# A change to a kernel

A Trainium2 kernel in raw Bass. Each change is traced through the code before it is run; then its result is given, and at the end why.

## The inputs

The reference program's inputs, by name, type and shape:

~~~text
x: float32 [32, 32, 128]
ctx_1024: float32 [32, 257, 128]
L0_xattn_wq: float32 [128, 128]
L0_xattn_bq: float32 [128]
L0_xattn_wk: float32 [128, 128]
L0_xattn_bk: float32 [128]
L0_xattn_wv: float32 [128, 128]
L0_xattn_bv: float32 [128]
L0_xattn_wo: float32 [128, 128]
L0_xattn_bo: float32 [128]
L0_attn_WA: float32 [128, 128]
L0_attn_WB: float32 [128, 128]
L0_attn_WAf: float32 [128, 128]
L0_attn_WBf: float32 [128, 128]
L0_attn_w1: float32 [1, 128]
L0_attn_w2: float32 [1, 128]
L0_attn_b: float32 [1]
L0_attn_Wc: float32 [1, 128]
L0_ffn_gate_kernel: float32 [128, 8]
L0_ffn_w0: float32 [8, 128, 512]
L0_ffn_w1: float32 [8, 128, 512]
L0_ffn_wo: float32 [8, 512, 128]
~~~

## The kernel

This version passes the check below. Parts that the changes do not touch are left out, as marked.

~~~python
from contextlib import ExitStack
import concourse.bass as bass
from concourse import mybir
F32 = mybir.dt.float32
BF16 = mybir.dt.bfloat16
I32 = mybir.dt.int32
U32 = mybir.dt.uint32
ALU = mybir.AluOpType
ACT = mybir.ActivationFunctionType
AX = mybir.AxisListType
B, SQ, D = 32, 32, 128
SKV = 257
KEYS = 256
H, HD = 16, 8
G, J = 4, 4
TOK = B * SQ
NT = TOK // 128
BPT = 128 // SQ
E, F, FC = 8, 512, 4
HALF = TOK // 2
TOPK = 2
SLOT_TILES = (TOPK * TOK + E * 127) // 128
SLOT_BUFS = 4
ROW = D + 2
EPS = 1e-5
Q_SCALE = float(HD) ** -0.5
W_Q, W_K, W_V, W_O, W_B, W_BF = (slice(n * D, (n + 1) * D) for n in range(6))
V_BQ, V_BK, V_W1, V_W2, V_B = (slice(n, n + 1) for n in range(5))
def build(nc, x, ctx_keys, ctx_last, weights, vectors, rows, gate, w01, wo, out):
    with ExitStack() as stack:
        def sb(name, shape, dt=F32):
            return stack.enter_context(nc.sbuf_tensor(name, shape, dt))
        def sem(name):
            return stack.enter_context(nc.semaphore(name))
        x_tok = sb("x_tok", [128, NT, D])
        x1_tok = sb("x1_tok", [128, NT, D])
        x2_tok = sb("x2_tok", [128, NT, D])
        w_sb = sb("w_sb", [128, 6 * D])
        vec_sb = sb("vec_sb", [128, 5])
        row_sb = sb("row_sb", [128, 2, D])
        gate_sb = sb("gate_sb", [128, E])
        last_sb = sb("last_sb", [128, B])
        last_rep = sb("last_rep", [128, B, SQ])
        ident = sb("ident", [128, 128])
        head_mask = sb("head_mask", [128, H])
        expert_no = sb("expert_no", [128, E])
        norm_tok = sb("norm_tok", [128, NT, D])
        norm_ft = sb("norm_ft", [128, TOK])
        stats = sb("stats", [128, NT, 6])
        mean_var = sb("mean_var", [128, NT, 2])
        var_eps = sb("var_eps", [128, NT])
        minus_half = sb("minus_half", [128, NT])
        rstd = sb("rstd", [128, NT])
        q_ft = sb("q_ft", [128, TOK])
        k_last = sb("k_last", [128, B])
        v_last = sb("v_last", [128, NT, D])
        ctx_sb = [sb(f"ctx_sb{n}", [128, KEYS]) for n in range(BPT)]
        k_sb = [sb(f"k_sb{n}", [128, SKV]) for n in range(2)]
        v_sb = [sb(f"v_sb{n}", [128, 2, D]) for n in range(2)]
        qbd_sb = [sb(f"qbd_sb{n}", [128, H, SQ]) for n in range(2)]
        neg_max = [sb(f"neg_max{n}", [128, G]) for n in range(2)]
        p_sb = [sb(f"p_sb{n}", [128, G, SKV]) for n in range(2)]
        pt_sb = [sb(f"pt_sb{n}", [128, 2, G * 128]) for n in range(2)]
        sum_last = sb("sum_last", [128, 2, B, G])
        sum_last_tok = sb("sum_last_tok", [128, 2, NT, H])
        r_sum = sb("r_sum", [128, NT, H])
# ... lines 67 to 79 left out
        before = sb("before", [128, 128], BF16)
# ... lines 81 to 106 left out
        table = nc.dram_tensor("table", (SLOT_TILES * 128, ROW), F32).ap()
        bank = [stack.enter_context(nc.psum_tensor(f"bank{n}", [128, 512], F32)) for n in range(8)]
        s_bank = bank[0:4]
        pt_bank = bank[4:6]
        kv_bank = bank[6]
        o_bank = bank[7]
        x_in, w_in, vec_in, row_in, gate_in, last_in = (
            sem(n) for n in ("x_in", "w_in", "vec_in", "row_in", "gate_in", "last_in"))
        ctx_in = [sem(f"ctx_in{n}") for n in range(BPT)]
        expert_in, table_cleared, rows_scattered, out_started = (
            sem(n) for n in ("expert_in", "table_cleared", "rows_scattered", "out_started"))
        slot_in = [sem(f"slot_in{n}") for n in range(SLOT_BUFS)]
        out_done = sem("out_done")
        kv_done, k_ready, k_last_ready, v_ready, qbd_ready = (
            sem(n) for n in ("kv_done", "k_ready", "k_last_ready", "v_ready", "qbd_ready"))
        scores_done, max_ready, probs_ready, pt_done, pt0_ready, pt1_ready = (
            sem(n) for n in ("scores_done", "max_ready", "probs_ready", "pt_done", "pt0_ready", "pt1_ready"))
        last_kept, pv_done, o_taken = (sem(n) for n in ("last_kept", "pv_done", "o_taken"))
        slot_turned, slot_ft_ready, gate_half_done, up_half_done, silu_ready, hid_ready = (
            sem(n) for n in ("slot_turned", "slot_ft_ready", "gate_half_done", "up_half_done",
                             "silu_ready", "hid_ready"))
        meta_kept = sem("meta_kept")
        hid_turned, hid_ft_ready, y_done, y_ready = (
            sem(n) for n in ("hid_turned", "hid_ft_ready", "y_done", "y_ready"))
# ... lines 131 to 135 left out
        pre_done, q_ready, v_last_ready, kl_ready = (
            sem(n) for n in ("pre_done", "q_ready", "v_last_ready", "kl_ready"))
# ... lines 138 to 145 left out
        block = stack.enter_context(nc.Block())
        def tile(t):
            return slice(t * 128, (t + 1) * 128)
        def slot_loads(s):
            return 16 * (s // SLOT_BUFS + 1)
        @block.sync
        def _(sp):
            sp.dma_start(x_tok[:], x.rearrange("(t p) d -> p t d", p=128)).then_inc(x_in, 16)
            sp.dma_start(w_sb[:], weights).then_inc(w_in, 16)
            sp.dma_start(vec_sb[:], vectors).then_inc(vec_in, 16)
            sp.dma_start(last_sb[:], ctx_last).then_inc(last_in, 16)
            for k in range(BPT):
# ... lines 158 to 161 left out
            sp.dma_start(table.rearrange("(s p) r -> p s r", p=128),
                         empty_row[:].unsqueeze(1).to_broadcast([128, SLOT_TILES, ROW])).then_inc(table_cleared, 16)
            sp.dma_start(w01_sb[:, 0, :, :], w01[0]).then_inc(expert_in, 16)
            sp.dma_start(wo_sb[:, 0, :, :], wo[0]).then_inc(expert_in, 16)
            with sp.Fori(1, B // BPT) as i:
                for k in range(BPT):
                    sp.wait_ge(kv_done, BPT * i + (k - BPT + 1))
                    sp.dma_start(ctx_sb[k][:], ctx_keys[:, BPT * i + k, :]).then_inc(ctx_in[k], 16)
                sp.dma_start(w01_sb[:, bass.ds(i, 1), :, :].rearrange("p e m f -> p (e m f)"),
                             w01[bass.ds(i, 1)].rearrange("e p m f -> p (e m f)")).then_inc(expert_in, 16)
                sp.dma_start(wo_sb[:, bass.ds(i, 1), :, :].rearrange("p e c d -> p (e c d)"),
                             wo[bass.ds(i, 1)].rearrange("e p c d -> p (e c d)")).then_inc(expert_in, 16)
            sp.wait_ge(x2_ready, 1)
            sp.dma_start(out.rearrange("(t p) d -> p t d", p=128), x2_tok[:]).then_inc(out_started, 16)
            sp.wait_ge(rows_scattered, 16 * TOPK * NT)
            for s in range(SLOT_TILES):
                if s >= SLOT_BUFS:
                    sp.wait_ge(slot_turned, s - SLOT_BUFS + 1)
                    sp.wait_ge(meta_kept, s - SLOT_BUFS + 1)
                sp.dma_start(slot_sb[s % SLOT_BUFS][:], table[tile(s), :]).then_inc(slot_in[s % SLOT_BUFS], 16)
            sp.wait_ge(out_done, 16 * SLOT_TILES)
        @block.gpsimd
        def _(pool):
            steps = [0]
            def own(ins):
                steps[0] += 1
                ins.then_inc(pool_step, 1)
                pool.wait_ge(pool_step, steps[0])
            def inverse_root(nth):
                pool.wait_ge(var_ready, nth)
                pool.tensor_tensor(rstd[:], var_eps[:], minus_half[:], ALU.pow).then_inc(rstd_ready, 1)
            own(pool.memset(minus_half[:], -0.5))
            inverse_root(1)
            own(pool.memset(ident[:], 0.0))
            pool.affine_select(out=ident[:], in_=ident[:], compare_op=ALU.not_equal, fill=1.0, base=0,
                               pattern=[[-1, 128]], channel_multiplier=1).then_inc(consts_ready, 1)
            own(pool.memset(head_mask[:], 1.0))
            own(pool.affine_select(out=head_mask[:], in_=head_mask[:], compare_op=ALU.is_ge, fill=0.0,
                                   base=0, pattern=[[-HD, H]], channel_multiplier=1))
            own(pool.affine_select(out=head_mask[:], in_=head_mask[:], compare_op=ALU.is_ge, fill=0.0,
                                   base=HD - 1, pattern=[[HD, H]], channel_multiplier=-1))
            pool.wait_ge(last_in, 16)
            pool.tensor_copy(last_rep[:], last_sb[:].unsqueeze(2).to_broadcast([128, B, SQ])
                             ).then_inc(last_rep_ready, 1)
            pool.iota(expert_no[:], [[1, E]], base=0, channel_multiplier=0,
                      allow_small_or_imprecise_dtypes=True).then_inc(consts_ready, 1)
            own(pool.memset(empty_row[:], 0.0))
            pool.memset(empty_row[:, D + 1:ROW], float(TOK)).then_inc(empty_ready, 1)
            pool.iota(rows_tok[:, :, :, D + 1], [[128, NT], [0, TOPK]], base=0, channel_multiplier=1,
                      allow_small_or_imprecise_dtypes=True).then_inc(consts_ready, 1)
            pool.iota(tile_starts[:], [[128, E]], base=0, channel_multiplier=0,
                      allow_small_or_imprecise_dtypes=True).then_inc(consts_ready, 1)
            pool.iota(tile_no[:], [[1, SLOT_TILES]], base=0, channel_multiplier=0,
                      allow_small_or_imprecise_dtypes=True).then_inc(consts_ready, 1)
            pool.memset(ones[:], 1.0).then_inc(consts_ready, 1)
            own(pool.memset(before[:], 1.0))
            own(pool.memset(expert_before[:], 1.0))
            pool.affine_select(out=before[:], in_=before[:], compare_op=ALU.is_gt, fill=0.0, base=0,
                               pattern=[[1, 128]], channel_multiplier=-1).then_inc(consts_ready, 1)
            pool.affine_select(out=expert_before[:], in_=expert_before[:], compare_op=ALU.is_gt, fill=0.0,
                               base=0, pattern=[[1, E], [-1, E]], channel_multiplier=0).then_inc(consts_ready, 1)
            pool.wait_ge(q_ready, 1)
            pool.wait_ge(kl_ready, 1)
            def batch(i, k, first=False):
                p = k % 2
                if not (first and k < 2):
                    pool.wait_ge(scores_done, G * BPT * i + G * (k - 1))
                pool.tensor_copy(k_sb[p][:, KEYS:SKV], k_last[:, bass.ds(BPT * i + k, 1)]
                                 ).then_inc(k_last_ready, 1)
                q = q_ft[:, bass.ds(SQ * BPT * i + SQ * k, SQ)].unsqueeze(1).to_broadcast([128, H, SQ])
                m = head_mask[:].unsqueeze(2).to_broadcast([128, H, SQ])
                pool.tensor_tensor(qbd_sb[p][:], q, m, ALU.mult).then_inc(qbd_ready, 1)
            def keep_last(i, k):
                pool.wait_ge(probs_ready, G * BPT * i + G * (k + 1))
                pool.tensor_copy(sum_last[:, 1, bass.ds(BPT * i + k, 1), :].rearrange("p a g -> p (a g)"),
                                 p_sb[k % 2][:, :, KEYS]).then_inc(last_kept, 1)
            batch(0, 0, True)
            batch(0, 1, True)
            for k in range(2, BPT):
                batch(0, k, True)
                keep_last(0, k - 2)
            with pool.Fori(1, B // BPT) as i:
                for k in range(BPT):
                    batch(i, k)
                    if k < 2:
# ... lines 247 to 253 left out
            pool.tensor_tensor(x1_tok[:], x_tok[:], row_sb[:, 1, :].unsqueeze(1).to_broadcast([128, NT, D]),
                               ALU.add).then_inc(xbo_ready, 1)
            inverse_root(2)
            u = norm_ft[:].rearrange("p (b q) -> p b q", q=SQ)
            pool.wait_ge(norm_ft_ready, 4)
            pool.tensor_copy(xf_ft[:, :, 0:1], u[:, :, 0:1]).then_inc(edges_ready, 1)
            pool.tensor_copy(xb_ft[:, :, SQ - 1:SQ], u[:, :, SQ - 1:SQ]).then_inc(edges_ready, 1)
            inverse_root(3)
            pool.wait_ge(normed, 3)
# ... lines 263 to 273 left out
            for s in range(SLOT_TILES):
# ... lines 275 to 279 left out
                pool.indirect_dma_start(
                    out, bass.IndirectOffsetOnAxis(y_tok[s % 2][:], 0), y_sb[s % 2][:], None,
                    bounds_check=last_token, oob_is_err=False, compute_op=ALU.add).then_inc(out_done, 16)
        @block.scalar
        def _(act):
            act.wait_ge(vec_in, 16)
            act.wait_ge(pre_done, 2)
            act.activation(k_last[:], kv_bank[:, 0:B], ACT.Identity, bias=vec_sb[:, V_BK]).then_inc(kl_ready, 1)
            for n in range(2):
                act.activation(v_last[:, 4 * n:4 * n + 4, :].rearrange("p t d -> p (t d)"), bank[2 + n][:],
                               ACT.Copy).then_inc(v_last_ready, 1)
            def keys_values(i, k, first=False):
                act.wait_ge(kv_done, BPT * i + (k + 1))
                if not (first and k < 2):
                    act.wait_ge(scores_done, G * BPT * i + G * (k - 1))
                act.activation(k_sb[k % 2][:, 0:KEYS], kv_bank[:, 0:KEYS], ACT.Identity,
                               bias=vec_sb[:, V_BK]).then_inc(k_ready, 1)
                if not (first and k < 2):
                    act.wait_ge(pv_done, BPT * i + (k - 1))
                act.activation(v_sb[k % 2][:].rearrange("p t d -> p (t d)"), kv_bank[:, KEYS:512],
                               ACT.Copy).then_inc(v_ready, 1)
            def softmax(i, k, first=False):
                p = k % 2
                if not (first and k < 2):
                    act.wait_ge(pt_done, 2 * BPT * i + 2 * (k - 1))
                    act.wait_ge(last_kept, BPT * i + (k - 1))
                for g in range(G):
                    act.wait_ge(max_ready, G * BPT * i + (G * k + g + 1))
                    act.activation(p_sb[p][:, g, :], s_bank[g][:, 0:SKV], ACT.Exp, bias=neg_max[p][:, g:g + 1],
                                   accum_out=sum_last[:, 0, bass.ds(BPT * i + k, 1), g]
                                   ).then_inc(probs_ready, 1)
            def turned(i, k, first=False):
                act.wait_ge(pt_done, 2 * BPT * i + 2 * (k + 1))
                if not (first and k < 2):
                    act.wait_ge(pv_done, BPT * i + (k - 1))
                act.activation(pt_sb[k % 2][:, 1, :], pt_bank[1][:], ACT.Copy).then_inc(pt1_ready, 1)
            def group(i, first=False, last=False):
                for k in range(BPT):
                    if first and k == 0:
                        keys_values(i, 0, True)
                    softmax(i, k, first)
                    if not (last and k == BPT - 1):
                        keys_values(i if k < BPT - 1 else i + 1, (k + 1) % BPT, first and k < BPT - 1)
                    turned(i, k, first)
            group(0, first=True)
            with act.Fori(1, B // BPT - 1) as i:
                group(i)
            group(B // BPT - 1, last=True)
            for n in range(2):
                act.wait_ge(att_turned, n + 1)
                act.activation(att_ft[:, n * HALF:(n + 1) * HALF], bank[4 + n][:], ACT.Copy).then_inc(att_ft_ready, 1)
            act.wait_ge(norm_turned, 4)
            act.activation(norm_ft[:, HALF:TOK], bank[5][:], ACT.Copy).then_inc(norm_ft_ready, 1)
            for n in range(2):
                act.wait_ge(mix_done, n + 1)
# ... lines 335 to 337 left out
            act.wait_ge(mix2_done, 1)
            act.activation(gamma[:], bank[6][:, 0:NT], ACT.Sigmoid, bias=vec_sb[:, V_B]).then_inc(gamma_ready, 1)
            act.wait_ge(norm_turned, 6)
            act.activation(norm_ft[:, HALF:TOK], bank[5][:], ACT.Copy).then_inc(norm_ft_ready, 1)
            act.wait_ge(top_ready, 1)
            for c in range(TOPK):
                act.activation(rows_tok[:, :, c, D], top_d[:], ACT.Sigmoid,
                               scale=1.0 - 2.0 * c).then_inc(top_w_ready, 1)
            def slot_features(s):
                act.wait_ge(slot_turned, s + 1)
                if s >= 2:
                    act.wait_ge(up_half_done, s - 1)
                act.activation(slot_ft[s % 2][:], bank[7][:, 0:128], ACT.Copy).then_inc(slot_ft_ready, 1)
# ... lines 351 to 359 left out
        def _(pe):
            def turn(src, dst_banks, count_sem):
                for n in range(2):
                    for t in range(4):
                        last = pe.transpose(dst_banks[n][:, tile(t)], src[:, 4 * n + t, :], ident[:])
                    last.then_inc(count_sem, 1)
# ... lines 366 to 369 left out
            for t in range(NT):
                last = pe.matmul(bank[2 + t // 4][:, tile(t % 4)],
                                 last_rep[:, BPT * t:BPT * (t + 1), :].rearrange("p b q -> p (b q)"),
                                 w_sb[:, W_V], start=True, stop=True)
            last.then_inc(pre_done, 2)
            pe.wait_ge(consts_ready, 1)
            pe.wait_ge(normed, 1)
            turn(norm_tok, bank[4:6], norm_turned)
            for n in range(2):
                pe.wait_ge(norm_ft_ready, n + 1)
                pe.matmul(bank[n][:], w_sb[:, W_Q], norm_ft[:, n * HALF:(n + 1) * HALF],
                          start=True, stop=True).then_inc(pre_done, 1)
            def keys_values(i, k, first=False):
                if first and k == 0:
                    pe.wait_ge(kl_ready, 1)
                else:
                    pe.wait_ge(k_ready, BPT * i + k)
                    pe.wait_ge(v_ready, BPT * i + k)
                pe.wait_ge(ctx_in[k], 16 * i + 16)
                pe.matmul(kv_bank[:, 0:KEYS], w_sb[:, W_K], ctx_sb[k][:], start=True, stop=True)
                for t in range(2):
                    last = pe.matmul(kv_bank[:, KEYS + 128 * t:KEYS + 128 * (t + 1)], ctx_sb[k][:, tile(t)],
                                     w_sb[:, W_V], start=True, stop=True)
                last.then_inc(kv_done, 1)
            def scores(i, k, first=False):
                pe.wait_ge(k_ready, BPT * i + (k + 1))
                pe.wait_ge(k_last_ready, BPT * i + (k + 1))
                pe.wait_ge(qbd_ready, BPT * i + (k + 1))
                for g in range(G):
                    if first and k == 0:
                        if g == 0:
                            pe.wait_ge(q_ready, 1)
                            pe.wait_ge(v_last_ready, 2)
                    else:
                        pe.wait_ge(probs_ready, G * BPT * i + (G * (k - 1) + g + 1))
                    pe.matmul(s_bank[g][:, 0:SKV],
                              qbd_sb[k % 2][:, J * g:J * (g + 1), :].rearrange("p h q -> p (h q)"),
                              k_sb[k % 2][:], start=True, stop=True).then_inc(scores_done, 1)
            def turn_probs(i, k, first=False):
                pe.wait_ge(probs_ready, G * BPT * i + G * (k + 1))
                for t in range(2):
                    if not (first and k == 0):
                        pe.wait_ge((pt0_ready, pt1_ready)[t], BPT * i + k)
                    for g in range(G):
                        last = pe.transpose(pt_bank[t][:, tile(g)], p_sb[k % 2][:, g, tile(t)], ident[:])
                    last.then_inc(pt_done, 1)
            def weigh_values(i, k, first=False):
                pe.wait_ge(v_ready, BPT * i + (k + 1))
                pe.wait_ge(pt0_ready, BPT * i + (k + 1))
                pe.wait_ge(pt1_ready, BPT * i + (k + 1))
                if not (first and k == 0):
                    pe.wait_ge(o_taken, BPT * i + k)
                for g in range(G):
                    for t in range(2):
                        last = pe.matmul(o_bank[:, tile(g)], pt_sb[k % 2][:, t, tile(g)], v_sb[k % 2][:, t, :],
                                         start=(t == 0), stop=(t == 1))
                last.then_inc(pv_done, 1)
            def group(i, first=False, last=False):
                for k in range(BPT):
                    more = not (last and k == BPT - 1)
                    after = (i, k + 1) if k < BPT - 1 else (i + 1, 0)
                    turn_probs(i, k, first)
                    if more:
                        scores(*after)
                    weigh_values(i, k, first)
                    if more and not (last and k == BPT - 2):
                        keys_values(*((i, k + 2) if k < BPT - 2 else (i + 1, k - 2)))
            keys_values(0, 0, True)
            scores(0, 0, True)
            keys_values(0, 1)
            group(0, first=True)
            with pe.Fori(1, B // BPT - 1) as i:
                group(i)
            group(B // BPT - 1, last=True)
            pe.wait_ge(att_ready, 1)
            turn(att_tok, bank[4:6], att_turned)
# ... lines 446 to 454 left out
            for m in range(2):
                for n in range(2):
                    pe.matmul(bank[2 * m + n][:], w_sb[:, (W_B, W_BF)[m]], norm_ft[:, n * HALF:(n + 1) * HALF],
                              start=True, stop=True).then_inc(mix_done, 1)
            pe.wait_ge(xf_ready, 2)
            pe.wait_ge(s_ready, 1)
# ... lines 461 to 491 left out
            def turn_slots(s):
                pe.wait_ge(slot_in[s % SLOT_BUFS], slot_loads(s))
                if s >= 1:
                    pe.wait_ge(slot_ft_ready, s)
                pe.transpose(bank[7][:, 0:128], slot_sb[s % SLOT_BUFS][:, 0:D], ident[:]).then_inc(slot_turned, 1)
            def half_hidden(s, m):
                if m == 0:
                    pe.wait_ge(slot_ft_ready, s + 1)
                if s >= 2:
                    pe.wait_ge((silu_ready, hid_ready)[m], s - 1)
                pe.matmul(bank[2 * m + s % 2][:], slot_ft[s % 2][:],
                          w01_sb[:, bass.ds(expert[s], 1), m, :].rearrange("p e f -> p (e f)"),
                          start=True, stop=True).then_inc((gate_half_done, up_half_done)[m], 1)
            def turn_hidden(s):
                pe.wait_ge(hid_ready, s + 1)
                if s >= 1:
                    pe.wait_ge(hid_ft_ready, s)
                for c in range(FC):
                    last = pe.transpose(bank[4][:, tile(c)], hid_sb[s % 2][:, tile(c)], ident[:])
                last.then_inc(hid_turned, 1)
            def project(s):
                pe.wait_ge(hid_ft_ready, s + 1)
                if s >= 1:
                    pe.wait_ge(y_ready, s)
                for c in range(FC):
                    last = pe.matmul(bank[5][:, 0:D], hid_ft[s % 2][:, c, :],
                                     wo_sb[:, bass.ds(expert[s], 1), c, :].rearrange("p e d -> p (e d)"),
                                     start=(c == 0), stop=(c == FC - 1))
                last.then_inc(y_done, 1)
# ... lines 521 to 537 left out
        def _(dve):
            steps = [0]
            def own(ins):
                steps[0] += 1
                ins.then_inc(dve_step, 1)
                dve.wait_ge(dve_step, steps[0])
            def layer_norm(src, nth, dst):
# ... lines 545 to 549 left out
                own(last)
                dve.tensor_scalar(var_eps[:], mean_var[:, :, 1], EPS, None, ALU.add).then_inc(var_ready, 1)
                dve.wait_ge(rstd_ready, nth)
                for t in range(NT):
                    last = dve.tensor_scalar(dst[:, t, :], src[:, t, :], mean_var[:, t, 0:1],
                                             rstd[:, t:t + 1], ALU.subtract, ALU.mult)
                last.then_inc(normed, 1)
            dve.wait_ge(x_in, 16)
            layer_norm(x_tok, 1, norm_tok)
            for n in range(2):
                dve.wait_ge(norm_turned, n + 1)
                dve.tensor_copy(norm_ft[:, n * HALF:(n + 1) * HALF], bank[4 + n][:]).then_inc(norm_ft_ready, 1)
            dve.wait_ge(vec_in, 16)
            for n in range(2):
                dve.wait_ge(pre_done, 3 + n)
                last = dve.tensor_scalar(q_ft[:, n * HALF:(n + 1) * HALF], bank[n][:], vec_sb[:, V_BQ], Q_SCALE,
                                         ALU.add, ALU.mult)
            last.then_inc(q_ready, 1)
            def maxima(i, k):
                for g in range(G):
                    dve.wait_ge(scores_done, G * BPT * i + (G * k + g + 1))
                    dve.tensor_reduce(neg_max[k % 2][:, g:g + 1], s_bank[g][:, 0:SKV], AX.X, ALU.max,
                                      negate=True).then_inc(max_ready, 1)
            def turned(i, k, first=False):
                dve.wait_ge(pt_done, 2 * BPT * i + (2 * k + 1))
                if not (first and k < 2):
                    dve.wait_ge(pv_done, BPT * i + (k - 1))
                dve.tensor_copy(pt_sb[k % 2][:, 0, :], pt_bank[0][:]).then_inc(pt0_ready, 1)
            def take_output(i, k):
                dve.wait_ge(pv_done, BPT * i + (k + 1))
                for j in range(J):
                    src = diagonal(o_bank, j)
                    dst = att_tok[SQ * k:SQ * (k + 1), bass.ds(i, 1), :].rearrange(
                        "p t (g j d) -> p (t g) j d", g=G, j=J)[:, :, j, :]
                    last = dve.tensor_copy(dst, src)
                last.then_inc(o_taken, 1)
            def diagonal(tensor, j):
                ap = tensor[SQ * j:SQ * (j + 1), HD * j:HD * (j + 1)].copy()
                (row, p), (one, d) = ap.ap
                return bass.AP(ap.tensor, ap.offset, [[row, p], [128 + J * HD, G], [one, d]])
            def group(i, first=False, last=False):
                for k in range(BPT):
                    if first and k == 0:
                        maxima(0, 0)
                    turned(i, k, first)
                    if not (last and k == BPT - 1):
                        maxima(*((i, k + 1) if k < BPT - 1 else (i + 1, 0)))
                    take_output(i, k)
            group(0, first=True)
            with dve.Fori(1, B // BPT - 1) as i:
                group(i)
            group(B // BPT - 1, last=True)
            dve.wait_ge(last_kept, B)
            for j in range(J):
# ... lines 604 to 612 left out
            vl = v_last[:].rearrange("p t (h d) -> p t h d", d=HD)
            dve.wait_ge(v_last_ready, 2)
            own(dve.reciprocal(r_sum[:], sum_last_tok[:, 0, :, :]))
            own(dve.tensor_tensor(vl, vl, sum_last_tok[:, 1, :, :].unsqueeze(3).to_broadcast(heads), ALU.mult))
# ... lines 617 to 619 left out
            dve.tensor_tensor(att_tok[:], att_tok[:], row_sb[:, 0, :].unsqueeze(1).to_broadcast([128, NT, D]),
                              ALU.add).then_inc(att_ready, 1)
            dve.wait_ge(xbo_ready, 1)
            dve.wait_ge(wo_done, 1)
# ... lines 624 to 628 left out
            dve.wait_ge(norm_turned, 3)
            dve.tensor_copy(norm_ft[:, 0:HALF], bank[4][:]).then_inc(norm_ft_ready, 1)
            for n in range(2):
                dve.wait_ge(mix_done, 3 + n)
# ... lines 633 to 637 left out
            dve.tensor_tensor(s_ft[:].rearrange("p (b q) -> p b q", q=SQ), xf_ft[:], xb_ft[:],
                              ALU.add).then_inc(s_ready, 1)
            dve.wait_ge(gamma_ready, 1)
            dve.wait_ge(mix2_done, 2)
# ... lines 642 to 650 left out
            own(last)
            dve.tensor_tensor(x2_tok[:], x2_tok[:], x1_tok[:], ALU.add).then_inc(x2_ready, 1)
            dve.wait_ge(x2_ready, 1)
            layer_norm(x2_tok, 3, rows_tok[:, :, 0, 0:D])
            dve.wait_ge(norm_turned, 5)
            dve.tensor_copy(norm_ft[:, 0:HALF], bank[4][:]).then_inc(norm_ft_ready, 1)
            dve.wait_ge(logits_done, 1)
            own(dve.tensor_copy(logits[:].rearrange("p t e -> p (t e)"), bank[7][:, 0:NT * E]))
            for t in range(NT):
                last = dve.max(top[:, t, :], logits[:, t, :])
            own(last)
            dve.tensor_tensor(top_d[:], top[:, :, 0], top[:, :, 1], ALU.subtract).then_inc(top_ready, 1)
            for t in range(NT):
                last = dve.max_index(top_at[:, t, :], top[:, t, :], logits[:, t, :])
# ... lines 665 to 671 left out
            own(last)
            dve.tensor_tensor(chosen[:], pick[:, 0, :, :], pick[:, 1, :, :], ALU.add).then_inc(chosen_ready, 1)
            ee = [128, E, E]
            dve.wait_ge(ranks_done, 2)
# ... lines 676 to 695 left out
            def keep_meta(s):
                dve.wait_ge(slot_in[s % SLOT_BUFS], slot_loads(s))
                dve.tensor_copy(slot_meta[:, s, :], slot_sb[s % SLOT_BUFS][:, D:ROW]).then_inc(meta_kept, 1)
            def hidden_features(s):
                dve.wait_ge(hid_turned, s + 1)
                if s >= 2:
                    dve.wait_ge(y_done, s - 1)
                dve.tensor_copy(hid_ft[s % 2][:].rearrange("p c r -> p (c r)"), bank[4][:]).then_inc(hid_ft_ready, 1)
            def weigh_output(s):
                dve.wait_ge(y_done, s + 1)
                dve.wait_ge(meta_kept, s + 1)
                if s >= 2:
                    dve.wait_ge(out_done, 16 * (s - 1))
                dve.tensor_copy(y_tok[s % 2][:], slot_meta[:, s, 1:2])
                dve.tensor_scalar(y_sb[s % 2][:], bank[5][:, 0:D], slot_meta[:, s, 0:1], None,
                                  ALU.mult).then_inc(y_ready, 1)
            keep_meta(0)
            for s in range(SLOT_TILES):
# ... lines 714 to 721 left out
                dve.tensor_tensor(hid_sb[s % 2][:], silu_sb[s % 2][:], bank[2 + s % 2][:],
                                  ALU.mult).then_inc(hid_ready, 1)
                if s >= 1:
                    weigh_output(s - 1)
            hidden_features(SLOT_TILES - 1)
            weigh_output(SLOT_TILES - 1)
def kernel(**inputs):
    import numpy as np
    import concourse.bacc as bacc
    from concourse.bass_utils import run_bass_kernel_spmd
    a = {name: np.asarray(value) for name, value in inputs.items()}
    ctx = a["ctx_1024"].transpose(2, 0, 1)
    arrays = {
        "x": a["x"].reshape(TOK, D),
        "ctx_keys": ctx[:, :, 0:KEYS],
        "ctx_last": ctx[:, :, KEYS],
        "weights": np.concatenate([a["L0_xattn_wq"].T, a["L0_xattn_wk"].T, a["L0_xattn_wv"].T,
                                   a["L0_xattn_wo"].T, a["L0_attn_WB"].T, a["L0_attn_WBf"].T], axis=1),
        "vectors": np.stack([a["L0_xattn_bq"], a["L0_xattn_bk"], a["L0_attn_w1"][0], a["L0_attn_w2"][0],
                             np.broadcast_to(a["L0_attn_b"], (D,))], axis=1),
        "rows": np.stack([a["L0_xattn_bv"], a["L0_xattn_bo"]]),
        "gate": a["L0_ffn_gate_kernel"],
        "w01": np.stack([a["L0_ffn_w0"], a["L0_ffn_w1"]], axis=2),
        "wo": a["L0_ffn_wo"].reshape(E, FC, 128, D).transpose(0, 2, 1, 3),
    }
    arrays = {name: np.ascontiguousarray(value) for name, value in arrays.items()}
    nc = bacc.Bacc("TRN2", target_bir_lowering=False, num_devices=1)
    args = [nc.dram_tensor(name, v.shape, mybir.dt.from_np(v.dtype), kind="ExternalInput").ap()
            for name, v in arrays.items()]
    out = nc.dram_tensor("out", (TOK, D), F32, kind="ExternalOutput").ap()
# ... lines 752 to 755 left out
~~~

## The check

Each version is built for the chip and then run in the instruction-level simulator with its race detector on. The run must end, and the outputs must be finite and agree with the reference within bounds. A version can fail by a data race, a semaphore race, a deadlock, NaN or inf, wrong values, a read of memory that it has not written, or a refusal by the build. The simulator fills memory that was never written with NaN and refuses most reads of bytes that still belong to an earlier tile. The race detector takes semaphore waits and drains, with what follows from them, as order. Queue order serves between TensorE's matmuls and transposes, except in the row-tile case below; on another engine it does not order a compute instruction's write after an earlier compute instruction's read, whatever the distance. It also counts as data races, when nothing orders them, two engines on one PSUM bank and 32-partition quadrant, reads included; two matmuls from different row tiles of one tiling mode into one bank and quadrant; and two Pool instructions in which different Q7 cores both read or both write the same 16 partitions, the cores being counted from each operand's start partition. A wait on an engine's compute instruction covers its earlier compute instructions. Most reads of SBUF or PSUM bytes last written under another tensor's name are refused, padding included.

## Change 1, to the kernel above

~~~diff
--- before.py
+++ after.py
@@ -2,6 +2,7 @@
 import concourse.bass as bass
 from concourse import mybir
 F32 = mybir.dt.float32
+F32R = mybir.dt.float32r
 BF16 = mybir.dt.bfloat16
 I32 = mybir.dt.int32
 U32 = mybir.dt.uint32
@@ -10,6 +11,8 @@
 AX = mybir.AxisListType
 B, SQ, D = 32, 32, 128
 SKV = 257
+SKP = 258
+HF = D // 2
 KEYS = 256
 H, HD = 16, 8
 G, J = 4, 4
@@ -24,8 +27,8 @@
 ROW = D + 2
 EPS = 1e-5
 Q_SCALE = float(HD) ** -0.5
-W_Q, W_K, W_V, W_O, W_B, W_BF = (slice(n * D, (n + 1) * D) for n in range(6))
-V_BQ, V_BK, V_W1, V_W2, V_B = (slice(n, n + 1) for n in range(5))
+W_Q0, W_Q1, W_K, W_V, W_O, W_B, W_BF = (slice(n * D, (n + 1) * D) for n in range(7))
+V_BQ0, V_BQ1, V_BK, V_W1, V_W2, V_B = (slice(n, n + 1) for n in range(6))
 def build(nc, x, ctx_keys, ctx_last, weights, vectors, rows, gate, w01, wo, out):
     with ExitStack() as stack:
         def sb(name, shape, dt=F32):
@@ -35,14 +38,14 @@
         x_tok = sb("x_tok", [128, NT, D])
         x1_tok = sb("x1_tok", [128, NT, D])
         x2_tok = sb("x2_tok", [128, NT, D])
-        w_sb = sb("w_sb", [128, 6 * D])
-        vec_sb = sb("vec_sb", [128, 5])
+        w_sb = sb("w_sb", [128, 7 * D])
+        vec_sb = sb("vec_sb", [128, 6])
         row_sb = sb("row_sb", [128, 2, D])
         gate_sb = sb("gate_sb", [128, E])
         last_sb = sb("last_sb", [128, B])
         last_rep = sb("last_rep", [128, B, SQ])
         ident = sb("ident", [128, 128])
-        head_mask = sb("head_mask", [128, H])
+        head_mask = sb("head_mask", [128, H // 2])
         expert_no = sb("expert_no", [128, E])
         norm_tok = sb("norm_tok", [128, NT, D])
         norm_ft = sb("norm_ft", [128, TOK])
@@ -51,13 +54,15 @@
         var_eps = sb("var_eps", [128, NT])
         minus_half = sb("minus_half", [128, NT])
         rstd = sb("rstd", [128, NT])
-        q_ft = sb("q_ft", [128, TOK])
+        q_twice = sb("q_twice", [128, 2, TOK])
+        q_parts = [sb(f"q_parts{n}", [128, 2, 2, SQ], F32R) for n in range(2)]
         k_last = sb("k_last", [128, B])
         v_last = sb("v_last", [128, NT, D])
         ctx_sb = [sb(f"ctx_sb{n}", [128, KEYS]) for n in range(BPT)]
-        k_sb = [sb(f"k_sb{n}", [128, SKV]) for n in range(2)]
-        v_sb = [sb(f"v_sb{n}", [128, 2, D]) for n in range(2)]
-        qbd_sb = [sb(f"qbd_sb{n}", [128, H, SQ]) for n in range(2)]
+        k_sb = [sb(f"k_sb{n}", [128, SKP]) for n in range(2)]
+        k_split = [sb(f"k_split{n}", [128, 2, SKP], F32R) for n in range(2)]
+        v_sb = [sb(f"v_sb{n}", [128, 2, D]) for n in range(BPT)]
+        qbd_sb = [sb(f"qbd_sb{n}", [128, 4, H // 2, SQ], F32R) for n in range(2)]
         neg_max = [sb(f"neg_max{n}", [128, G]) for n in range(2)]
         p_sb = [sb(f"p_sb{n}", [128, G, SKV]) for n in range(2)]
         pt_sb = [sb(f"pt_sb{n}", [128, 2, G * 128]) for n in range(2)]
@@ -117,8 +122,9 @@
             sem(n) for n in ("expert_in", "table_cleared", "rows_scattered", "out_started"))
         slot_in = [sem(f"slot_in{n}") for n in range(SLOT_BUFS)]
         out_done = sem("out_done")
-        kv_done, k_ready, k_last_ready, v_ready, qbd_ready = (
-            sem(n) for n in ("kv_done", "k_ready", "k_last_ready", "v_ready", "qbd_ready"))
+        kv_done, k_ready, k_last_ready, v_ready, q_parts_ready, qbd_ready = (
+            sem(n) for n in ("kv_done", "k_ready", "k_last_ready", "v_ready", "q_parts_ready", "qbd_ready"))
+        k_high_ready, k_split_ready = sem("k_high_ready"), sem("k_split_ready")
         scores_done, max_ready, probs_ready, pt_done, pt0_ready, pt1_ready = (
             sem(n) for n in ("scores_done", "max_ready", "probs_ready", "pt_done", "pt0_ready", "pt1_ready"))
         last_kept, pv_done, o_taken = (sem(n) for n in ("last_kept", "pv_done", "o_taken"))
@@ -196,10 +202,14 @@
             pool.affine_select(out=ident[:], in_=ident[:], compare_op=ALU.not_equal, fill=1.0, base=0,
                                pattern=[[-1, 128]], channel_multiplier=1).then_inc(consts_ready, 1)
             own(pool.memset(head_mask[:], 1.0))
-            own(pool.affine_select(out=head_mask[:], in_=head_mask[:], compare_op=ALU.is_ge, fill=0.0,
-                                   base=0, pattern=[[-HD, H]], channel_multiplier=1))
-            own(pool.affine_select(out=head_mask[:], in_=head_mask[:], compare_op=ALU.is_ge, fill=0.0,
-                                   base=HD - 1, pattern=[[HD, H]], channel_multiplier=-1))
+            for n in range(2):
+                pool.memset(k_sb[n][:, SKV:SKP], 0.0)
+            for h in range(2):
+                rows_h = head_mask[HF * h:HF * (h + 1), :]
+                own(pool.affine_select(out=rows_h, in_=rows_h, compare_op=ALU.is_ge, fill=0.0,
+                                       base=0, pattern=[[-HD, H // 2]], channel_multiplier=1))
+                own(pool.affine_select(out=rows_h, in_=rows_h, compare_op=ALU.is_ge, fill=0.0,
+                                       base=HD - 1, pattern=[[HD, H // 2]], channel_multiplier=-1))
             pool.wait_ge(last_in, 16)
             pool.tensor_copy(last_rep[:], last_sb[:].unsqueeze(2).to_broadcast([128, B, SQ])
                              ).then_inc(last_rep_ready, 1)
@@ -225,18 +235,34 @@
             def batch(i, k, first=False):
                 p = k % 2
                 if not (first and k < 2):
+                    pool.wait_ge(k_split_ready, BPT * i + (k - 1))
                     pool.wait_ge(scores_done, G * BPT * i + G * (k - 1))
                 pool.tensor_copy(k_sb[p][:, KEYS:SKV], k_last[:, bass.ds(BPT * i + k, 1)]
                                  ).then_inc(k_last_ready, 1)
-                q = q_ft[:, bass.ds(SQ * BPT * i + SQ * k, SQ)].unsqueeze(1).to_broadcast([128, H, SQ])
-                m = head_mask[:].unsqueeze(2).to_broadcast([128, H, SQ])
-                pool.tensor_tensor(qbd_sb[p][:], q, m, ALU.mult).then_inc(qbd_ready, 1)
+                q = q_twice[:, :, bass.ds(SQ * BPT * i + SQ * k, SQ)]
+                pool.tensor_copy(q_parts[p][:, 0, :, :], q).then_inc(q_parts_ready, 1)
+                pool.wait_ge(q_parts_ready, 2 * BPT * i + (2 * k + 1))
+                pool.tensor_tensor(q_parts[p][:, 1, :, :], q, q_parts[p][:, 0, :, :], ALU.subtract
+                                   ).then_inc(q_parts_ready, 1)
+                pool.wait_ge(q_parts_ready, 2 * BPT * i + (2 * k + 2))
+                shape = [128, 4, H // 2, SQ]
+                pool.tensor_tensor(qbd_sb[p][:],
+                                   q_parts[p][:].rearrange("p s h q -> p (s h) q").unsqueeze(2).to_broadcast(shape),
+                                   head_mask[:].unsqueeze(1).unsqueeze(3).to_broadcast(shape),
+                                   ALU.mult).then_inc(qbd_ready, 1)
+                pool.wait_ge(k_ready, BPT * i + (k + 1))
+                pool.wait_ge(k_last_ready, BPT * i + (k + 1))
+                for h in range(2):
+                    half = slice(HF * h, HF * (h + 1))
+                    last = pool.tensor_copy(k_split[p][half, h, :], k_sb[p][half, :])
+                last.then_inc(k_high_ready, 1)
             def keep_last(i, k):
                 pool.wait_ge(probs_ready, G * BPT * i + G * (k + 1))
                 pool.tensor_copy(sum_last[:, 1, bass.ds(BPT * i + k, 1), :].rearrange("p a g -> p (a g)"),
                                  p_sb[k % 2][:, :, KEYS]).then_inc(last_kept, 1)
             batch(0, 0, True)
             batch(0, 1, True)
+            pool.wait_ge(q_ready, 2)
             for k in range(2, BPT):
                 batch(0, k, True)
                 keep_last(0, k - 2)
@@ -291,12 +317,12 @@
             def keys_values(i, k, first=False):
                 act.wait_ge(kv_done, BPT * i + (k + 1))
                 if not (first and k < 2):
-                    act.wait_ge(scores_done, G * BPT * i + G * (k - 1))
+                    act.wait_ge(k_split_ready, BPT * i + (k - 1))
                 act.activation(k_sb[k % 2][:, 0:KEYS], kv_bank[:, 0:KEYS], ACT.Identity,
                                bias=vec_sb[:, V_BK]).then_inc(k_ready, 1)
-                if not (first and k < 2):
-                    act.wait_ge(pv_done, BPT * i + (k - 1))
-                act.activation(v_sb[k % 2][:].rearrange("p t d -> p (t d)"), kv_bank[:, KEYS:512],
+                if not first:
+                    act.wait_ge(pv_done, BPT * i + (k - BPT + 1))
+                act.activation(v_sb[k][:].rearrange("p t d -> p (t d)"), kv_bank[:, KEYS:512],
                                ACT.Copy).then_inc(v_ready, 1)
             def softmax(i, k, first=False):
                 p = k % 2
@@ -317,9 +343,12 @@
                 for k in range(BPT):
                     if first and k == 0:
                         keys_values(i, 0, True)
+                        keys_values(i, 1, True)
                     softmax(i, k, first)
-                    if not (last and k == BPT - 1):
-                        keys_values(i if k < BPT - 1 else i + 1, (k + 1) % BPT, first and k < BPT - 1)
+                    if k < 2:
+                        keys_values(i, k + 2, first)
+                    elif not last:
+                        keys_values(i + 1, k - 2)
                     turned(i, k, first)
             group(0, first=True)
             with act.Fori(1, B // BPT - 1) as i:
@@ -377,8 +406,11 @@
             turn(norm_tok, bank[4:6], norm_turned)
             for n in range(2):
                 pe.wait_ge(norm_ft_ready, n + 1)
-                pe.matmul(bank[n][:], w_sb[:, W_Q], norm_ft[:, n * HALF:(n + 1) * HALF],
-                          start=True, stop=True).then_inc(pre_done, 1)
+                if n == 1:
+                    pe.wait_ge(v_last_ready, 2)
+                for h in range(2):
+                    pe.matmul(bank[2 * n + h][:], w_sb[:, (W_Q0, W_Q1)[h]], norm_ft[:, n * HALF:(n + 1) * HALF],
+                              start=True, stop=True).then_inc(pre_done, 1)
             def keys_values(i, k, first=False):
                 if first and k == 0:
                     pe.wait_ge(kl_ready, 1)
@@ -392,19 +424,20 @@
                                      w_sb[:, W_V], start=True, stop=True)
                 last.then_inc(kv_done, 1)
             def scores(i, k, first=False):
-                pe.wait_ge(k_ready, BPT * i + (k + 1))
-                pe.wait_ge(k_last_ready, BPT * i + (k + 1))
+                pe.wait_ge(k_split_ready, BPT * i + (k + 1))
                 pe.wait_ge(qbd_ready, BPT * i + (k + 1))
                 for g in range(G):
                     if first and k == 0:
                         if g == 0:
-                            pe.wait_ge(q_ready, 1)
-                            pe.wait_ge(v_last_ready, 2)
+                            pe.wait_ge(q_ready, 2)
                     else:
                         pe.wait_ge(probs_ready, G * BPT * i + (G * (k - 1) + g + 1))
-                    pe.matmul(s_bank[g][:, 0:SKV],
-                              qbd_sb[k % 2][:, J * g:J * (g + 1), :].rearrange("p h q -> p (h q)"),
-                              k_sb[k % 2][:], start=True, stop=True).then_inc(scores_done, 1)
+                    half, heads = g // 2, slice(J * (g % 2), J * (g % 2 + 1))
+                    for part in range(2):
+                        last = pe.matmul(s_bank[g][:, 0:SKP],
+                                         qbd_sb[k % 2][:, 2 * part + half, heads, :].rearrange("p h q -> p (h q)"),
+                                         k_split[k % 2][:, half, :], start=(part == 0), stop=(part == 1))
+                    last.then_inc(scores_done, 1)
             def turn_probs(i, k, first=False):
                 pe.wait_ge(probs_ready, G * BPT * i + G * (k + 1))
                 for t in range(2):
@@ -421,7 +454,7 @@
                     pe.wait_ge(o_taken, BPT * i + k)
                 for g in range(G):
                     for t in range(2):
-                        last = pe.matmul(o_bank[:, tile(g)], pt_sb[k % 2][:, t, tile(g)], v_sb[k % 2][:, t, :],
+                        last = pe.matmul(o_bank[:, tile(g)], pt_sb[k % 2][:, t, tile(g)], v_sb[k][:, t, :],
                                          start=(t == 0), stop=(t == 1))
                 last.then_inc(pv_done, 1)
             def group(i, first=False, last=False):
@@ -432,11 +465,14 @@
                     if more:
                         scores(*after)
                     weigh_values(i, k, first)
-                    if more and not (last and k == BPT - 2):
-                        keys_values(*((i, k + 2) if k < BPT - 2 else (i + 1, k - 2)))
+                    if k == 0:
+                        keys_values(i, 3)
+                    elif not last:
+                        keys_values(i + 1, k - 1)
             keys_values(0, 0, True)
+            keys_values(0, 1)
             scores(0, 0, True)
-            keys_values(0, 1)
+            keys_values(0, 2)
             group(0, first=True)
             with pe.Fori(1, B // BPT - 1) as i:
                 group(i)
@@ -561,10 +597,19 @@
                 dve.tensor_copy(norm_ft[:, n * HALF:(n + 1) * HALF], bank[4 + n][:]).then_inc(norm_ft_ready, 1)
             dve.wait_ge(vec_in, 16)
             for n in range(2):
-                dve.wait_ge(pre_done, 3 + n)
-                last = dve.tensor_scalar(q_ft[:, n * HALF:(n + 1) * HALF], bank[n][:], vec_sb[:, V_BQ], Q_SCALE,
-                                         ALU.add, ALU.mult)
-            last.then_inc(q_ready, 1)
+                for h in range(2):
+                    dve.wait_ge(pre_done, 3 + 2 * n + h)
+                    last = dve.tensor_scalar(q_twice[:, h, n * HALF:(n + 1) * HALF], bank[2 * n + h][:],
+                                             vec_sb[:, (V_BQ0, V_BQ1)[h]], Q_SCALE, ALU.add, ALU.mult)
+                last.then_inc(q_ready, 1)
+            def low_keys(i, k):
+                p = k % 2
+                dve.wait_ge(k_high_ready, BPT * i + (k + 1))
+                for h in range(2):
+                    half, other = slice(HF * h, HF * (h + 1)), slice(HF * (1 - h), HF * (2 - h))
+                    last = dve.tensor_tensor(k_split[p][other, h, :], k_sb[p][half, :], k_split[p][half, h, :],
+                                             ALU.subtract)
+                last.then_inc(k_split_ready, 1)
             def maxima(i, k):
                 for g in range(G):
                     dve.wait_ge(scores_done, G * BPT * i + (G * k + g + 1))
@@ -590,10 +635,16 @@
             def group(i, first=False, last=False):
                 for k in range(BPT):
                     if first and k == 0:
+                        low_keys(0, 0)
                         maxima(0, 0)
+                        low_keys(0, 1)
                     turned(i, k, first)
                     if not (last and k == BPT - 1):
                         maxima(*((i, k + 1) if k < BPT - 1 else (i + 1, 0)))
+                    if k < 2:
+                        low_keys(i, k + 2)
+                    elif not last:
+                        low_keys(i + 1, k - 2)
                     take_output(i, k)
             group(0, first=True)
             with dve.Fori(1, B // BPT - 1) as i:
@@ -731,13 +782,14 @@
     from concourse.bass_utils import run_bass_kernel_spmd
     a = {name: np.asarray(value) for name, value in inputs.items()}
     ctx = a["ctx_1024"].transpose(2, 0, 1)
+    wq, bq = a["L0_xattn_wq"].T, a["L0_xattn_bq"]
     arrays = {
         "x": a["x"].reshape(TOK, D),
         "ctx_keys": ctx[:, :, 0:KEYS],
         "ctx_last": ctx[:, :, KEYS],
-        "weights": np.concatenate([a["L0_xattn_wq"].T, a["L0_xattn_wk"].T, a["L0_xattn_wv"].T,
+        "weights": np.concatenate([wq[:, 0:HF], wq[:, 0:HF], wq[:, HF:D], wq[:, HF:D], a["L0_xattn_wk"].T, a["L0_xattn_wv"].T,
                                    a["L0_xattn_wo"].T, a["L0_attn_WB"].T, a["L0_attn_WBf"].T], axis=1),
-        "vectors": np.stack([a["L0_xattn_bq"], a["L0_xattn_bk"], a["L0_attn_w1"][0], a["L0_attn_w2"][0],
+        "vectors": np.stack([np.tile(bq[0:HF], 2), np.tile(bq[HF:D], 2), a["L0_xattn_bk"], a["L0_attn_w1"][0], a["L0_attn_w2"][0],
                              np.broadcast_to(a["L0_attn_b"], (D,))], axis=1),
         "rows": np.stack([a["L0_xattn_bv"], a["L0_xattn_bo"]]),
         "gate": a["L0_ffn_gate_kernel"],
~~~

### Trace

1. The hunks in order; n = 4i+k is the batch number.
- Constants: `F32R`, `SKP = 258`, `HF = 64`; seven weight slices, six vector slices.
- Buffers: `w_sb`, `vec_sb` wider; `head_mask` [128,8]; `q_twice`, `q_parts`, `k_split` new; `k_sb` 258 wide; four `v_sb`; `qbd_sb` [128,4,8,32] in F32R.
- Semaphores: `q_parts_ready`, `k_high_ready`, `k_split_ready`.
- Pool setup: memset of `k_sb` column 257; mask built per 64-partition half.
- Pool `batch`: splits q, masks it, copies `k_sb` halves into `k_split`; `q_ready >= 2` before batch 2.
- ACT `keys_values`: new waits, `v_sb[k]`, runs two batches ahead.
- PE: four q matmuls into banks 0 to 3; `scores` is two accumulating matmuls of 258 columns; `v_sb[k]`; `keys_values` three ahead.
- DVE: four q evacuations, `q_ready` twice; `low_keys` new.
- Host: q weights and bias duplicated per half.

2. Prologue banks. `pre_done` is 2 after the `last_rep` matmuls, then 3, 4, 5, 6 for banks 0, 1, 2, 3; DVE waits `3 + 2 * n + h`, the same values. Can the q matmuls overwrite banks 2 and 3 while ACT copies `v_last`? `pe.wait_ge(v_last_ready, 2)` at `n == 1` stops that, and it also replaces the wait removed from `scores`. The first score matmul follows `q_ready >= 2`, so all four banks have been read out. `q_ready >= 1` covers tokens 0 to 511 for batches 0 and 1.

3. Pool setup. The two `k_sb` memsets carry no increment, but the next `own` wait covers them, so column 257 is written under `k_sb` before any read. The h=1 selects start at partition 64, so core 0 serves partitions 64 to 79 by the check's count. Each stands between two `own` waits, so no other Pool instruction overlaps them. Whether the channel index counts from the operand's start partition, the Trainium skill does not say; that bears on values only.

4. Pool `batch(0,0)`, instruction by instruction:
- a: copy to `k_sb[0][:, 256]`, 128 partitions, `k_last_ready` 1.
- b: copy to `q_parts[0][:,0]`, `q_parts_ready` 1, waited.
- c: subtract, `q_parts_ready` 2, waited.
- d: `tensor_tensor(qbd_sb[p][:], ...)`, 128 partitions from 0, `qbd_ready` 1.
- waits `k_ready >= 1` and `k_last_ready >= 1`.
- e: copy on partitions 0 to 63.
- f: copy on partitions 64 to 127, `k_high_ready` 1.

Is d ordered before f? `k_last_ready` is a's increment and covers nothing later than a. `k_ready` comes from ACT's `keys_values(0,0)`, which follows `kv_done >= 1`, which follows `kl_ready` and `ctx_in[0]`; `qbd_ready` is nowhere in that chain. Pool itself never waits on `qbd_ready`. The Trainium skill, GPSIMD Engine Reference, warns that consecutive Pool instructions are no barrier between the Q7 cores, each core moving on once its own share is done.

Cores from each operand's start: in d, partitions 64 to 79 belong to core 4, and 80 to 127 to cores 5, 6, 7. In f both operands start at 64, so cores 0 to 3 read and write those four groups. In e the cores are those of d, which is harmless. The tensors of d and f differ, but the check's rule speaks of the same 16 partitions and includes read with read. So d and f are a counted race, with no order on any schedule.

5. The neighbour after f. `batch(0,1,True)` skips both opening waits, so its a (core 4 writes `k_sb[1]` on partitions 64 to 79 and reads `k_last`) follows f with nothing between: a second pair of the same kind. At n = 17 (i=4, k=1) the opening waits are `k_split_ready >= 16` and `scores_done >= 64`, which cover f of batch 15 but not f of batch 16. At n = 31 the pair d, f stands as at n = 0. The fault recurs in every batch.

6. Buffer reuse across engines, for n = 2, 17, 31.
- ACT writes `k_sb[p]` after `k_split_ready >= n-1` (1, 16, 30). That is `low_keys(n-2)`, which waited `k_high_ready >= n-1`, so the Pool and DVE readers are both done. PE no longer reads `k_sb`, so the dropped `scores_done` wait is not missed.
- Pool writes `k_split[p]`, `qbd_sb[p]` after `scores_done >= 4(n-1)` (4, 64, 120) and `k_split_ready >= n-1`.
- `q_parts[p]` was last read by d of n-2; `scores(n-2)` waited on that `qbd_ready`, so the same `scores_done` wait orders the rewrite.
- DVE's write of `k_split[p][other, h]` follows `k_high_ready >= n+1`, and through Pool the scores of n-2.
- `v_sb[k]` is rewritten after `pv_done >= n-3` (n=4: 1, n=31: 28), the `weigh_values` of n-4. Batches 0 to 3 are first writes.
- `kv_bank` is rewritten after `k_ready` and `v_ready >= n`.

7. Progress. PE: kv0, kv1, scores0, kv2, then per batch turn(n), scores(n+1), weigh(n), kv(n+3). ACT: kv0, kv1, then softmax(n), kv(n+2), turned(n). Does softmax(2) starve? It needs `last_kept >= 1`, issued after Pool's batch 2, which needs `k_ready >= 3` from ACT's kv2, issued after softmax(0) and needing only `kv_done >= 3` and `k_split_ready >= 1`. Does weigh(0) block kv3? It needs turned(0) on ACT, which follows kv2, already served. scores(2) needs `low_keys(2)`, issued after maxima(1). In the last group PE issues kv31 at k=0, ACT kv30 and kv31, DVE `low_keys` 30 and 31: 32 of each, and no cycle in the printed lines. The rest of Pool's loop is left out.

8. `low_keys` and operands. h=0 reads partitions 0 to 63 and writes [64:128, 0]; h=1 reads 64 to 127 and writes [0:64, 1]. The two are disjoint, and with e and f all four quarters of `k_split` are written before `k_split_ready`. Both SBUF inputs start on the same partition, which is what the Trainium skill, VectorE: DVE Perf Modes, says the compiler compares. The 258 fp32 columns are 1032 bytes, inside one bank, and `start=(part == 0)` opens one group per bank. On F32R as a Pool or DVE operand, and on a DVE output shifted by 64 partitions, the Trainium skill does not say; a refusal stays possible but is not shown. SBUF grows by about 16 KiB per partition; the total cannot be formed.

9. Values. For g = 2, half = 1: `qbd_sb` index 1 (high q) and 3 (low q) meet `k_split[:, 1]`, with low k on partitions 0 to 63 and high k on 64 to 127, both for features 64 to 127, and q duplicated to match. The sum is the full product. Column 257 is zero and lies outside `0:SKV`.

10. Weighing. The semaphore counts, bank use and progress close. The unordered Pool pair of step 4 is present on every schedule and is met in batch 0, before any output exists. A build refusal over F32R or the shifted output would come earlier but rests on nothing printed. A pass would need the Pool rule to apply to shared bytes only. The forecast is a data race between the `qbd_sb` multiply and the copy on partitions 64 to 127.

Verdict before the run: it fails with a data race (chance of passing: 17 in 100).

### Result

The version failed with a data race.

~~~text
RaceCondition: Serialization hazard (Pool instruction with Q7 core 4 reading SBUF partitions 64-79 then Pool instruction with Q7 core 0 reading SBUF partitions 64-79): the earlier instruction is Pool instruction #32 and engine Pool is only synchronized with Pool instructions through #31 when the current instruction issues; two Q7 cores both reading, or both writing, the same 16 SBUF partitions at the same time can corrupt data and hang the Pool engine (seen on trn2 hardware). Make the Pool engine wait for the earlier instruction's completion before it issues the current one.
Earlier instruction:
I-244 :  PL TensorTensor wait:S[q_parts_ready]>=2 out=[dt.float32r@qbd_sb0_set:[[1024, 128], [1, 1024]]] in=[dt.float32r@q_parts0_set:[[128, 128], [32, 4], [0, 8], [1, 32]], dt.float32@head_mask_set:[[8, 128], [0, 4], [1, 8], [0, 32]]] op=AluOpType.mult  update:S[qbd_ready]++1
Current instruction:
I-248 :  PL TensorCopy out=[dt.float32r@k_split0_set+33282:[[516, 64], [1, 258]]] in=[dt.float32@k_sb0_set+16512:[[258, 64], [1, 258]]]  update:S[k_high_ready]++1
~~~

## Trying a fix

Steps 4 and 5 found this: earlier I-244 is the `qbd_sb` multiply, current I-248 the half-1 `k_split` copy. Pool needs a `qbd_ready` wait before the half copies, and a `k_high_ready` wait after them for the next `batch` or `keep_last`, the same slip reversed.

~~~diff
--- before.py
+++ after.py
@@ -251,4 +251,5 @@
                                    head_mask[:].unsqueeze(1).unsqueeze(3).to_broadcast(shape),
                                    ALU.mult).then_inc(qbd_ready, 1)
+                pool.wait_ge(qbd_ready, BPT * i + (k + 1))
                 pool.wait_ge(k_ready, BPT * i + (k + 1))
                 pool.wait_ge(k_last_ready, BPT * i + (k + 1))
@@ -257,4 +258,5 @@
                     last = pool.tensor_copy(k_split[p][half, h, :], k_sb[p][half, :])
                 last.then_inc(k_high_ready, 1)
+                pool.wait_ge(k_high_ready, BPT * i + (k + 1))
             def keep_last(i, k):
                 pool.wait_ge(probs_ready, G * BPT * i + G * (k + 1))
~~~

Each semaphore rises once per batch, so batch n waits for n + 1 on increments already issued by Pool itself; no cycle arises. The first wait closes the pair in the message, the second closes the pairs after the upper-half copy, `keep_last` included. No memory or semaphore is added. What remains is a fault the race hid: the half-mask's channel index, the F32R values, or the left-out Pool lines. That risk is moderate. Chance of passing: 84 in 100.

The patched version passed the check.

The run confirms that the two waits together cure the hazard and that the outputs are within bounds; it was not on a chip. The second wait was not tested alone. Pool gives up overlap between the multiply and both half copies, and between the copies and its next instruction. The lower-half copy did not need the first wait, which could stand in the `h = 1` trip before the upper-half copy.

## Why change 1 failed

The deciding rule comes from the message and the check: two Q7 cores may not both read, or both write, the same 16 partitions unordered, even in different tensors. Before the change the multiply was safe because its Pool neighbours, as far as they are printed, started at partition 0, so each partition group kept its core. The message reports corruption and hangs on trn2.

The trace in hindsight. Step 4 decided it, naming the pair and cores 4 and 0. It took the core count from the check.

The build accepted F32R on Pool and DVE and the shifted DVE output, which settles step 8's doubts for this build. The passing run also bears out the values of step 9 and the half masks whose channel index step 3 left open.

Step 5's second pair was not reached by the failing run; the patched version orders it with the `k_high_ready` wait. From batch 2 of the first group the printed neighbour after f is `keep_last`, which step 5 does not name; the same wait covers it.

Step 5 at n = 17 and step 7 rested on the partly left-out Pool loop. Step 2's `pre_done` start of 2 rested on a PE prologue with left-out lines.

To carry over. When a change adds a Pool compute instruction, count its Q7 cores from each operand's start partition, and do the same for the Pool instructions before and after it. Where different cores both read, or both write, the same 16 partitions, in any tensors, the later instruction must come after a wait that covers the earlier one's completion, or after an explicit drain of Pool.
